# Work added to the GpSimd gather and scatter loop of the expert phase

A Trainium2 kernel in raw Bass, reviewed for correctness before it was run.

## The reference

~~~python
import numpy as np
import jax
import jax.numpy as jnp
def _softmax(x, axis=-1):
    return jax.nn.softmax(x, axis=axis)
def _gelu(x):
    return jax.nn.gelu(x, approximate=True)
def _silu(x):
    return jax.nn.silu(x)
def _sigmoid(x):
    return jax.nn.sigmoid(x)
def _layernorm(x, axis=-1, eps=1e-05):
    m = jnp.mean(x, axis=axis, keepdims=True)
    v = jnp.var(x, axis=axis, keepdims=True)
    return (x - m) / jnp.sqrt(v + eps)
def _scatter_add(tgt, idx, src, axis=0):
    return tgt.at[idx].add(src)
def _segment_sum(src, seg, n):
    return jax.ops.segment_sum(src, seg, n)
kernel_name = 'mk_decoder_postln_d1_seqx_r8_0469ca'
def setup_inputs(seed: int=0):
    np.random.seed(seed)
    _w = jnp.asarray
    def _rec_inputs():
        import jax
        import jax.numpy as jnp
        _rk = jax.random.key(seed)
        x = 0.0003765 + 1 * jax.random.normal(jax.random.fold_in(_rk, 1), (16, 128, 256), jnp.float32)
        _lenS = 128 - jax.random.randint(jax.random.fold_in(_rk, 7), (16,), 0, max(1, 128 // 4) + 1, jnp.int32)
        _lenS2 = 128 - jax.random.randint(jax.random.fold_in(_rk, 8), (16,), 0, max(1, 128 // 4) + 1, jnp.int32)
        _ctx_2048P = jax.random.normal(jax.random.fold_in(_rk, 11), (16, 16, 256), jnp.float32)
        _ctx_2048c = jax.random.dirichlet(jax.random.fold_in(_rk, 511), 0.3 * jnp.ones((16,), jnp.float32), (16, 128))
        _ctx_2048t = jnp.einsum('bsk,bkd->bsd', _ctx_2048c, _ctx_2048P)
        _ctx_2048t = _ctx_2048t * jax.lax.rsqrt(jnp.mean(jnp.square(_ctx_2048t)) + 1e-12) * 0.953939
        ctx_2048 = -0.000292821 + 1.00034 * (_ctx_2048t + 0.3 * jax.random.normal(jax.random.fold_in(_rk, 611), (16, 128, 256), jnp.float32))
        return (x, ctx_2048)
    x, ctx_2048 = _rec_inputs()
    def _L0_attn_setup():
        import jax, jax.numpy as jnp
        import numpy as np
        EPS = 1e-08
        C_RGLRU = 8.0
        def rmsnorm(x, w):
            rms = jnp.sqrt(jnp.mean(x * x, axis=-1, keepdims=True) + EPS)
            return w * (x / rms)
        def causal_depthwise_conv(x, conv_w, conv_b):
            K = conv_w.shape[0]
            S = x.shape[1]
            xp = jnp.pad(x, ((0, 0), (K - 1, 0), (0, 0)))
            y = sum((conv_w[k] * xp[:, k:k + S, :] for k in range(K)))
            return y + conv_b
        def rg_lru(x, ga_W, ga_b, gx_W, gx_b, a_param):
            r = jax.nn.sigmoid(x @ ga_W + ga_b)
            i = jax.nn.sigmoid(x @ gx_W + gx_b)
            log_a = -C_RGLRU * jax.nn.softplus(a_param) * r
            a = jnp.exp(log_a)
            mult = jnp.sqrt(-jnp.expm1(2.0 * log_a))
            b = mult * (i * x)
            def combine(c1, c2):
                a1, b1 = c1
                a2, b2 = c2
                return (a1 * a2, a2 * b1 + b2)
            _, h = jax.lax.associative_scan(combine, (a, b), axis=1)
            return h
        D, H, F, K, B, S = (256, 256, 768, 4, 2, 256)
        key = jax.random.key(seed)
        ks = jax.random.split(key, 16)
        def lin(k, fan_in, shape):
            return jax.random.normal(k, shape, jnp.float32) * fan_in ** (-0.5)
        return {'x': jax.random.normal(ks[0], (B, S, D), jnp.float32), 'norm1_w': jnp.ones((D,), jnp.float32), 'left_W': lin(ks[1], D, (D, H)), 'left_b': jnp.zeros((H,), jnp.float32), 'right_W': lin(ks[2], D, (D, H)), 'right_b': jnp.zeros((H,), jnp.float32), 'conv_w': lin(ks[3], K, (K, H)), 'conv_b': jnp.zeros((H,), jnp.float32), 'ga_W': lin(ks[4], H, (H, H)), 'ga_b': jnp.zeros((H,), jnp.float32), 'gx_W': lin(ks[5], H, (H, H)), 'gx_b': jnp.zeros((H,), jnp.float32), 'a_param': jax.random.uniform(ks[6], (H,), jnp.float32, 0.5, 3.0), 'out_W': lin(ks[7], H, (H, D)), 'out_b': jnp.zeros((D,), jnp.float32), 'norm2_w': jnp.ones((D,), jnp.float32), 'up1_W': lin(ks[8], D, (D, F)), 'up1_b': jnp.zeros((F,), jnp.float32), 'up2_W': lin(ks[9], D, (D, F)), 'up2_b': jnp.zeros((F,), jnp.float32), 'down_W': lin(ks[10], F, (F, D)), 'down_b': jnp.zeros((D,), jnp.float32)}
    _L0_attn_all = _L0_attn_setup()
    _L0_attn_in = {k: v for k, v in _L0_attn_all.items() if k in ('norm1_w', 'left_W', 'left_b', 'right_W', 'right_b', 'conv_w', 'conv_b', 'ga_W', 'ga_b', 'gx_W', 'gx_b', 'a_param', 'out_W', 'out_b', 'norm2_w', 'up1_W', 'up1_b', 'up2_W', 'up2_b', 'down_W', 'down_b')}
    del _L0_attn_all
    def _L0_xattn_setup():
        import jax, jax.numpy as jnp
        import numpy as np
        key = jax.random.key(seed)
        k1, k2, k3, k4, k5 = jax.random.split(key, 5)
        B, D_MODEL, L = (2, 128, 256)
        HEAD_DIM = 8
        H = D_MODEL // HEAD_DIM
        return {'k': jax.random.normal(k1, (B, D_MODEL, L), dtype=jnp.float32), 'v': jax.random.normal(k2, (B, D_MODEL, L), dtype=jnp.float32), 'q': jax.random.normal(k3, (B, D_MODEL, L), dtype=jnp.float32), 'ssm_kernel': jax.random.normal(k4, (H, L), dtype=jnp.float32), 'D': jax.random.normal(k5, (H,), dtype=jnp.float32), 'head_dim': HEAD_DIM}
    _L0_xattn_all = _L0_xattn_setup()
    _L0_xattn_in = {k: v for k, v in _L0_xattn_all.items() if k in ('ssm_kernel', 'D')}
    del _L0_xattn_all
    def _L0_ffn_setup():
        import jax, jax.numpy as jnp
        import numpy as np
        H = 256
        F = 176
        E = 64
        TOP_K = 6
        CAP = 64
        SCALE = 1.0
        F_SH = 2 * F
        B, S = (1, 256)
        key = jax.random.key(seed)
        ks = jax.random.split(key, 8)
        s = 0.02
        return {'hidden_states': jax.random.normal(ks[0], (B, S, H), jnp.float32), 'gate_w': jax.random.normal(ks[1], (E, H), jnp.float32) * s, 'w_gate': jax.random.normal(ks[2], (E, H, F), jnp.float32) * s, 'w_up': jax.random.normal(ks[3], (E, H, F), jnp.float32) * s, 'w_down': jax.random.normal(ks[4], (E, F, H), jnp.float32) * s, 'sh_gate': jax.random.normal(ks[5], (F_SH, H), jnp.float32) * s, 'sh_up': jax.random.normal(ks[6], (F_SH, H), jnp.float32) * s, 'sh_down': jax.random.normal(ks[7], (H, F_SH), jnp.float32) * s}
    _L0_ffn_all = _L0_ffn_setup()
    _L0_ffn_in = {k: v for k, v in _L0_ffn_all.items() if k in ('gate_w', 'w_gate', 'w_up', 'w_down', 'sh_gate', 'sh_up', 'sh_down')}
    del _L0_ffn_all
    return {'x': x, 'ctx_2048': ctx_2048, 'L0_attn_norm1_w': _L0_attn_in['norm1_w'], 'L0_attn_left_W': _L0_attn_in['left_W'], 'L0_attn_left_b': _L0_attn_in['left_b'], 'L0_attn_right_W': _L0_attn_in['right_W'], 'L0_attn_right_b': _L0_attn_in['right_b'], 'L0_attn_conv_w': _L0_attn_in['conv_w'], 'L0_attn_conv_b': _L0_attn_in['conv_b'], 'L0_attn_ga_W': _L0_attn_in['ga_W'], 'L0_attn_ga_b': _L0_attn_in['ga_b'], 'L0_attn_gx_W': _L0_attn_in['gx_W'], 'L0_attn_gx_b': _L0_attn_in['gx_b'], 'L0_attn_a_param': _L0_attn_in['a_param'], 'L0_attn_out_W': _L0_attn_in['out_W'], 'L0_attn_out_b': _L0_attn_in['out_b'], 'L0_attn_norm2_w': _L0_attn_in['norm2_w'], 'L0_attn_up1_W': _L0_attn_in['up1_W'], 'L0_attn_up1_b': _L0_attn_in['up1_b'], 'L0_attn_up2_W': _L0_attn_in['up2_W'], 'L0_attn_up2_b': _L0_attn_in['up2_b'], 'L0_attn_down_W': _L0_attn_in['down_W'], 'L0_attn_down_b': _L0_attn_in['down_b'], 'L0_xattn_ssm_kernel': _L0_xattn_in['ssm_kernel'], 'L0_xattn_D': _L0_xattn_in['D'], 'L0_ffn_gate_w': _L0_ffn_in['gate_w'], 'L0_ffn_w_gate': _L0_ffn_in['w_gate'], 'L0_ffn_w_up': _L0_ffn_in['w_up'], 'L0_ffn_w_down': _L0_ffn_in['w_down'], 'L0_ffn_sh_gate': _L0_ffn_in['sh_gate'], 'L0_ffn_sh_up': _L0_ffn_in['sh_up'], 'L0_ffn_sh_down': _L0_ffn_in['sh_down']}
def reference(x, ctx_2048, L0_attn_norm1_w, L0_attn_left_W, L0_attn_left_b, L0_attn_right_W, L0_attn_right_b, L0_attn_conv_w, L0_attn_conv_b, L0_attn_ga_W, L0_attn_ga_b, L0_attn_gx_W, L0_attn_gx_b, L0_attn_a_param, L0_attn_out_W, L0_attn_out_b, L0_attn_norm2_w, L0_attn_up1_W, L0_attn_up1_b, L0_attn_up2_W, L0_attn_up2_b, L0_attn_down_W, L0_attn_down_b, L0_xattn_ssm_kernel, L0_xattn_D, L0_ffn_gate_w, L0_ffn_w_gate, L0_ffn_w_up, L0_ffn_w_down, L0_ffn_sh_gate, L0_ffn_sh_up, L0_ffn_sh_down):
    import jax
    import jax.numpy as jnp
    def _L0_attn_ref(x, norm1_w, left_W, left_b, right_W, right_b, conv_w, conv_b, ga_W, ga_b, gx_W, gx_b, a_param, out_W, out_b, norm2_w, up1_W, up1_b, up2_W, up2_b, down_W, down_b):
        import jax, jax.numpy as jnp
        import numpy as np
        EPS = 1e-08
        C_RGLRU = 8.0
        def rmsnorm(x, w):
            rms = jnp.sqrt(jnp.mean(x * x, axis=-1, keepdims=True) + EPS)
            return w * (x / rms)
        def causal_depthwise_conv(x, conv_w, conv_b):
            K = conv_w.shape[0]
            S = x.shape[1]
            xp = jnp.pad(x, ((0, 0), (K - 1, 0), (0, 0)))
            y = sum((conv_w[k] * xp[:, k:k + S, :] for k in range(K)))
            return y + conv_b
        def rg_lru(x, ga_W, ga_b, gx_W, gx_b, a_param):
            r = jax.nn.sigmoid(x @ ga_W + ga_b)
            i = jax.nn.sigmoid(x @ gx_W + gx_b)
            log_a = -C_RGLRU * jax.nn.softplus(a_param) * r
            a = jnp.exp(log_a)
            mult = jnp.sqrt(-jnp.expm1(2.0 * log_a))
            b = mult * (i * x)
            def combine(c1, c2):
                a1, b1 = c1
                a2, b2 = c2
                return (a1 * a2, a2 * b1 + b2)
            _, h = jax.lax.associative_scan(combine, (a, b), axis=1)
            return h
        gelu = lambda t: jax.nn.gelu(t, approximate=False)
        xn = rmsnorm(x, norm1_w)
        left = gelu(xn @ left_W + left_b)
        right = rg_lru(causal_depthwise_conv(xn @ right_W + right_b, conv_w, conv_b), ga_W, ga_b, gx_W, gx_b, a_param)
        x1 = left * right @ out_W + out_b + x
        x1n = rmsnorm(x1, norm2_w)
        mlp = gelu(x1n @ up1_W + up1_b) * (x1n @ up2_W + up2_b) @ down_W + down_b
        return mlp + x1
    def _L0_xattn_ref(k, v, q, ssm_kernel, D, head_dim):
        import jax, jax.numpy as jnp
        import numpy as np
        B, HD, L = k.shape
        H = HD // head_dim
        fft_size = 2 * L
        k_ = k.reshape(B, H, head_dim, L)
        v_ = v.reshape(B, H, head_dim, L)
        q_ = q.reshape(B, H, head_dim, L)
        kv = jnp.einsum('bhil,bhjl->bijhl', k_, v_)
        kv_f = jnp.fft.rfft(kv, n=fft_size)
        kernel_f = jnp.fft.rfft(ssm_kernel, n=fft_size)
        y = jnp.fft.irfft(kv_f * kernel_f, n=fft_size)[..., :L]
        out = y + kv * D[None, None, None, :, None]
        out = jnp.einsum('bijhl,bhil->bjhl', out, q_)
        out = jnp.transpose(out, (0, 2, 1, 3)).reshape(B, H * head_dim, L)
        return out.astype(k.dtype)
    def _L0_ffn_ref(hidden_states, gate_w, w_gate, w_up, w_down, sh_gate, sh_up, sh_down):
        import jax, jax.numpy as jnp
        import numpy as np
        H = 256
        F = 176
        E = 64
        TOP_K = 6
        CAP = 64
        SCALE = 1.0
        F_SH = 2 * F
        B, S = (1, 256)
        b, s, _ = hidden_states.shape
        x = hidden_states.reshape(-1, H)
        T = x.shape[0]
        logits = x.astype(jnp.float32) @ gate_w.astype(jnp.float32).T
        scores = jax.nn.softmax(logits, axis=-1)
        topk_w, topk_idx = jax.lax.top_k(scores, TOP_K)
        topk_w = topk_w * SCALE
        eid = topk_idx.reshape(-1)
        x_exp = jnp.repeat(x, TOP_K, axis=0)
        order = jnp.argsort(eid)
        eid_s = eid[order]
        counts = jnp.bincount(eid, length=E)
        starts = jnp.cumsum(counts) - counts
        pos = jnp.arange(T * TOP_K) - starts[eid_s]
        valid = pos < CAP
        pos_c = jnp.where(valid, pos, CAP)
        buf = jnp.zeros((E, CAP + 1, H), x.dtype).at[eid_s, pos_c].set(x_exp[order])
        g = jax.nn.silu(jnp.einsum('ech,ehf->ecf', buf, w_gate))
        u = jnp.einsum('ech,ehf->ecf', buf, w_up)
        d = jnp.einsum('ecf,efh->ech', g * u, w_down)
        out_s = jnp.where(valid[:, None], d[eid_s, pos_c], 0.0)
        out_exp = jnp.zeros_like(out_s).at[order].set(out_s)
        y = jnp.einsum('tkh,tk->th', out_exp.reshape(T, TOP_K, H), topk_w)
        y = y.astype(x.dtype).reshape(b, s, H)
        gs = jax.nn.silu(hidden_states @ sh_gate.T)
        us = hidden_states @ sh_up.T
        y = y + gs * us @ sh_down.T
        return y
    x = _layernorm(x + _L0_attn_ref(x, L0_attn_norm1_w, L0_attn_left_W, L0_attn_left_b, L0_attn_right_W, L0_attn_right_b, L0_attn_conv_w, L0_attn_conv_b, L0_attn_ga_W, L0_attn_ga_b, L0_attn_gx_W, L0_attn_gx_b, L0_attn_a_param, L0_attn_out_W, L0_attn_out_b, L0_attn_norm2_w, L0_attn_up1_W, L0_attn_up1_b, L0_attn_up2_W, L0_attn_up2_b, L0_attn_down_W, L0_attn_down_b), axis=-1)
    x = _layernorm(x + _L0_xattn_ref(ctx_2048, ctx_2048, x, L0_xattn_ssm_kernel, L0_xattn_D, 8), axis=-1)
    x = _layernorm(x + _L0_ffn_ref(x, L0_ffn_gate_w, L0_ffn_w_gate, L0_ffn_w_up, L0_ffn_w_down, L0_ffn_sh_gate, L0_ffn_sh_up, L0_ffn_sh_down), axis=-1)
    return x
_drawn_inputs = setup_inputs
def setup_inputs(seed=0):
    import zlib
    import numpy as np
    out = dict(_drawn_inputs(seed))
    spreads = {'L0_attn_norm1_w': (1.0, 0.2),
     'L0_attn_left_b': (0.0, 0.332),
     'L0_attn_right_b': (0.0, 0.1),
     'L0_attn_conv_b': (0.0, 0.275),
     'L0_attn_ga_b': (0.0, 0.8),
     'L0_attn_gx_b': (0.0, 0.8),
     'L0_attn_out_b': (0.0, 0.1),
     'L0_attn_norm2_w': (1.0, 0.2),
     'L0_attn_up1_b': (0.0, 0.1),
     'L0_attn_up2_b': (0.0, 0.1),
     'L0_attn_down_b': (0.0, 0.1)}
    factors = {'L0_attn_ga_W': 3.693,
     'L0_attn_a_param': 7.788,
     'L0_ffn_gate_w': 8.0,
     'L0_ffn_w_gate': 8.0,
     'L0_ffn_w_up': 8.0,
     'L0_ffn_w_down': 8.0,
     'L0_ffn_sh_gate': 2.89,
     'L0_ffn_sh_up': 2.846,
     'L0_ffn_sh_down': 2.855}
    for name, (base, spread) in spreads.items():
        noise = np.random.default_rng([zlib.crc32(name.encode()), seed]).standard_normal(out[name].shape)
        drawn = base * np.exp(spread * noise) if base else spread * noise
        out[name] = jnp.asarray(drawn.astype(out[name].dtype))
    for name, factor in factors.items():
        out[name] = (out[name] * factor).astype(out[name].dtype)
    return out
~~~

## The kernel before

This version passed the check below.

Parts that the change does not touch are left out, as marked.

~~~python
from contextlib import ExitStack
import concourse.bass as bass
from concourse import mybir
F32 = mybir.dt.float32
I32 = mybir.dt.int32
ALU = mybir.AluOpType
ACT = mybir.ActivationFunctionType
AX = mybir.AxisListType
P = 128
B, S, D = 16, 128, 256
T = B * S
C = D // P
G = 4
NB = B // G
TG = NB * S
F = 768
FJ = F // P
HD = 8
HEADS = S // HD
CH = 2 * HEADS
CH_DVE = 22
PAIRS = HD * (HD + 1) // 2
PW = PAIRS * NB
E, FE, CAP, TOPK = 64, 176, 64, 6
FH = FE // 2
FS = 352
FSC = [128, 128, 96]
EP = E // 2
FA = 64
FB = FH - FA
RING = 8
DRING = 6
WRING = 17
W_X2, W_CONV = 8, 3
ROW = D + 2 * E
NY = T * TOPK
HALF = TOPK * D // 2
NBLK = T // P
KW = P - 1 + D
DVE_SUMS = (3, 7, 11, 15)
POOL_SUMS = (2, 9)
PE_SUMS = tuple(b for b in range(NBLK) if b not in DVE_SUMS + POOL_SUMS)
EPS_RMS, EPS_LN, LRU_C = 1e-8, 1e-5, 8.0
COLS = {}
# ... lines 45 to 47 left out
NCOLS = sum(n for _, n in COLS.values())
DOFF = [sum(HD - k for k in range(d)) for d in range(HD)]
# ... lines 50 to 62 left out
def build(nc, x, ctx_in, cols_in, outb_in, downb_in, d_in, kpad_in, wlr_in, wg_in, wo_in, wup_in, wdn_in,
# ... lines 64 to 69 left out
    v.rows_dram = nc.dram_tensor("rows_dram", (T + P, ROW), F32, kind="Internal").ap()
    v.taps_dram = nc.dram_tensor("taps_dram", (HEADS, KW), F32, kind="Internal").ap()
    v.y_dram = nc.dram_tensor("y_dram", (NY, D), F32, kind="Internal").ap()
    v.u_dram = nc.dram_tensor("u_dram", (T, D), F32, kind="Internal").ap()
    with ExitStack() as stack:
        def sb(name, shape, dt=F32):
            return stack.enter_context(nc.sbuf_tensor(name, shape, dt))
        def sem(name):
            return stack.enter_context(nc.semaphore(name))
# ... lines 79 to 179 left out
        v.logit = sb("logit", [P, NB, E])
        v.pp = sb("pp", [P, NB, E + 2])
        v.pr = sb("pr", [P, NB, E + 2])
        v.flip = sb("flip", [P, 2, E])
# ... lines 184 to 193 left out
        v.tb = [stack.enter_context(nc.psum_tensor(f"tb{k}", [P, 512], F32)) for k in range(2)]
        v.mb = [stack.enter_context(nc.psum_tensor(f"mb{k}", [P, 512], F32)) for k in range(4)]
        v.kb = [stack.enter_context(nc.psum_tensor(f"kb{k}", [P, 512], F32)) for k in range(2)]
# ... lines 197 to 212 left out
def col(v, name, k, p=P):
    o, n = COLS[name]
    assert k < n
    return v.cols[0:p, o + k:o + k + 1]
def conv_bank(v, h, head):
    if head and h >= 12:
        return (v.tb[0], v.tb[1], v.kb[1], v.mb[0])[h - 12]
    return v.mb[h % 4]
def wait(e, sem, value):
    if not (isinstance(value, int) and value <= 0):
        e.wait_ge(sem, value)
def wait_apart(e, v, sem, value):
    if not isinstance(value, int):
        value = e.to_reg(value)
        e.wait_ge(v.s["consts_s"], 1)
    e.wait_ge(sem, value)
def over_groups(e, step):
    step(0, None, None)
    step(1, 0, None)
    for g in range(2, G):
        step(g, g - 1, g - 2)
    step(None, G - 1, G - 2)
def sync_program(nc, block, v):
    s = v.s
    @block.sync
    def _(e):
        def load_x(g):
            if not (isinstance(g, int) and g == 0):
                wait_apart(e, v, s["xn_s"], 4 * g)
                wait(e, s["xo_s"], g)
                wait(e, s["xs_s"], 2 * g)
            e.dma_start(v.xin, v.x[bass.ds(g * NB, NB), :, :].rearrange("b s d -> s b d")).then_inc(s["x_in"], 16)
        def load_ctx(g):
            if not (isinstance(g, int) and g == 0):
                wait_apart(e, v, s["kv_ready"], 4 * g)
            e.dma_start(v.ctxT[:], v.ctx_in[bass.ds(g, 1)].rearrange("o p c n -> (o p) c n")).then_inc(s["ctx_in_s"], 16)
        e.dma_start(v.taps, v.kpad_in).then_inc(s["taps_in"], 16)
        e.dma_start(v.d_sb[:], v.d_in.rearrange("o h -> h o")).then_inc(s["taps_in"], 16)
        load_x(0)
        e.dma_start(v.cols[:], v.cols_in).then_inc(s["consts_in"], 16)
        e.dma_start(v.wlr, v.wlr_in).then_inc(s["w_lr"], 16)
        e.dma_start(v.outb[:], v.outb_in.to_broadcast((P, D))).then_inc(s["consts_in"], 16)
        e.dma_start(v.downb[:], v.downb_in.to_broadcast((P, D))).then_inc(s["consts_in"], 16)
        e.dma_start(v.wg, v.wg_in).then_inc(s["w_gates"], 16)
        e.dma_start(v.wo, v.wo_in).then_inc(s["w_out"], 16)
        load_ctx(0)
        e.dma_start(v.wup, v.wup_in).then_inc(s["w_up"], 16)
        e.wait_ge(s["taps_s"], 1)
        e.dma_start(v.taps_dram, v.taps).then_inc(s["taps_out"], 16)
        e.dma_start(v.wdn, v.wdn_in).then_inc(s["w_down"], 16)
        e.wait_ge(s["taps_out"], 16)
        k = v.taps_dram[0:HEADS, 0:1]
        e.dma_start(v.hankel, bass.AP(k.tensor, k.offset, [[1, P], [KW, HEADS], [1, 2 * P]])).then_inc(s["tables"], 16)
        for dst, src in ((v.wgate[:], v.wgate_in), (v.wsh[:], v.wsh_in), (v.wshd[:], v.wshd_in)):
            e.dma_start(dst, src).then_inc(s["shw_in"], 16)
        load_x(1)
        e.wait_ge(s["idn"], 1)
        yv = v.y_dram.rearrange("(b p k) d -> p b (k d)", p=P, k=TOPK)
        for k in range(8):
            for h in range(2):
                e.dma_start(yv[:, 2 * k:2 * k + 2, h * HALF:(h + 1) * HALF], v.zeros[:, None, :].to_broadcast((P, 2, HALF)))\
                    .then_inc(s["zero_out"], 16)
        load_ctx(1)
        for g in range(2, G):
            load_x(g)
            load_ctx(g)
        def load_pair(p, place, name):
            e.dma_start(place[0], v.wgu_in[p:p + 1].rearrange("o p e c n -> (o p) e c n")).then_inc(s[name], 16)
            for f in range(2):
                e.dma_start(place[1][f * FA:(f + 1) * FA, 0:2, :], v.wd_in[p:p + 1, 0:FA, :, f, :].rearrange("o r e n -> (o r) e n"))\
                    .then_inc(s[name], 16)
            e.dma_start(place[1][0:4 * FB, 2, :], v.wd_in[p:p + 1, FA:FH].rearrange("o r e f n -> (o r e f) n")).then_inc(s[name], 16)
        for p in range(2):
            load_pair(p, v.ring[p], f"load{p}")
        e.wait_ge(s["x2_s"], 4 * G)
        for p in range(2, 2 + W_X2):
            load_pair(p, v.ring[p], f"load{p}")
        e.wait_ge(s["conv_done"], HEADS * G)
        for p in range(2 + W_X2, 2 + W_X2 + W_CONV):
            load_pair(p, v.ring[p], f"load{p}")
        e.wait_ge(s["o_tr"], 2 * G)
        for p in range(2 + W_X2 + W_CONV, WRING):
            load_pair(p, v.ring[p], f"load{p}")
        for p in range(WRING, EP):
            e.wait_ge(s["dn_done"], p - WRING + 1)
            load_pair(p, v.ring[p % WRING], f"load{p % WRING}")
        e.wait_ge(s["sums_out"], 16 * G)
        e.wait_ge(s["dn_done"], WRING)
        e.dma_start(v.yu, v.u_dram.rearrange("(b s) d -> s b d", s=P)).then_inc(s["u_in"], 16)
        for r in range(DRING):
            e.wait_ge(s[f"scat{r}"], 16 * len(range(r, EP, DRING)))
        for b in range(NBLK):
            e.dma_start(v.yin[b], v.y_dram[b * P * TOPK:(b + 1) * P * TOPK, :].rearrange("(s k) d -> s (k d)", k=TOPK)).then_inc(s[f"load{b}"], 16)
        for b in range(NBLK):
            e.wait_ge(s["f_s"], b + 1)
            e.dma_start(v.out[b], v.fin[:, b, :]).then_inc(s["out_s"], 16)
        e.wait_ge(s["out_s"], 16 * NBLK)
HDVE = 12
RDVE = 8
QSTEPS = 2 * HD - 1
QPART = 3
PDVE = 17
LAG = 4
def pool_program(nc, block, v):
    s = v.s
    psteps = Steps(s["qpool"], QSTEPS)
    @block.gpsimd
    def _(e):
        e.memset(v.zeros[:], 0.0).then_inc(s["idn"], 1)
        e.memset(v.ident[:], 0.0).then_inc(s["idn"], 1)
        e.wait_ge(s["idn"], 2)
        e.affine_select(out=v.ident[:], in_=v.ident[:], compare_op=ALU.not_equal, fill=1.0, base=0,
                        pattern=[[-1, P]], channel_multiplier=1).then_inc(s["idn"], 1)
        e.memset(v.flip[:], 0.0).then_inc(s["flip_s"], 1)
        e.wait_ge(s["flip_s"], 1)
        e.affine_select(out=v.flip[:], in_=v.flip[:], compare_op=ALU.not_equal, fill=1.0, base=1 - P,
                        pattern=[[E, 2], [1, E]], channel_multiplier=1).then_inc(s["flip_s"], 1)
        e.iota(v.tnum[:], pattern=[[-S, NB]], base=4096, channel_multiplier=-1, allow_small_or_imprecise_dtypes=True)
        e.iota(v.trash[:], pattern=[[1, 1]], base=T, channel_multiplier=1,
               allow_small_or_imprecise_dtypes=True).then_inc(s["tnum_s"], 1)
        e.dma_start(v.rows_dram[T:T + P, :], v.zeros[:, 0:ROW]).then_inc(s["rows_out"], 16)
        e.wait_ge(s["consts_in"], 16 * 3)
        def products(gt, hb):
            wait(e, s["ctx_in_s"], 16 * gt + 16)
            wait(e, s["conv_done"], HEADS * gt + 4 * (hb - 1))
            cx = v.ctxT[:].rearrange("p c (h n) -> p c h n", h=HEADS)[:, :, 4 * hb:4 * hb + 4, :]
            for d in range(HD):
                n = (HD - d) * NB
                last = e.tensor_tensor(v.kv[:, hb % 2, :, :, DOFF[d] * NB:DOFF[d] * NB + n],
                                       cx[:, :, :, 0:n], cx[:, :, :, d * NB:d * NB + n], ALU.mult)
            last.then_inc(s["kv_ready"], 1)
        def step(gh, gt, gs):
            if gt is not None:
                if gh is not None:
                    wait(e, s["cvs"], 8 * gh + 8)
                products(gt, 2)
                products(gt, 3)
            if gs is not None:
                rows_out(gs)
            if gh is not None:
                wait(e, s["x_in"], 16 * gh + 16)
                if gt is not None:
                    wait(e, s["x1n_s"], 4 * gh)
                e.tensor_tensor(v.xo, v.xin, v.outb[:, None, :].to_broadcast((P, NB, D)), ALU.add)\
                    .then_inc(s["xo_s"], 1)
                if gt is not None:
                    wait(e, s["x2_s"], 4 * gh)
                e.tensor_tensor(v.xs, v.xin, v.downb[:, None, :].to_broadcast((P, NB, D)), ALU.add)\
                    .then_inc(s["xs_s"], 1)
                products(gh, 0)
                products(gh, 1)
                wait(e, s["x1_s"], 2 * gh + 2)
                wait(e, s["x1n_s"], 4 * gh + 4)
                wait(e, s["xs_s"], 2 * gh + 1)
                e.tensor_tensor(v.xs, v.xs, v.xo, ALU.add).then_inc(s["xs_s"], 1)
            if gt is not None and gh is not None:
                psteps.begin(gt)
                wait(e, s["conv_evac"], HEADS * gt + HEADS)
                wait(e, s["q_s"], 2 * gt + 2)
                for f in query_products(e, v, psteps, slice(CH_DVE, CH)):
                    f()
                psteps.end()
            if gs is not None:
                store_sums(gs)
        def rows_out(g):
            wait(e, s["rows_s"], g + 1)
            e.dma_start(v.rows_dram[bass.ds(g * TG, TG), :].rearrange("(b s) n -> s b n", s=S), v.rows[:])\
                .then_inc(s["rows_out"], 16)
        def store_sums(g):
            wait(e, s["sh_s"], 2 * g + 2)
            e.dma_start(v.u_dram.rearrange("(b s) d -> s b d", s=S)[:, bass.ds(g * NB, NB), :], v.us[:]).then_inc(s["sums_out"], 16)
        over_groups(e, step)
        def gather(p):
            r = p % RING
            if p >= RING:
                e.wait_ge(s["g_tr"], p - RING + 1)
                e.wait_ge(s["yi_s"], p - RING + 1)
                e.wait_ge(s["prob_s"], p - RING + 1)
            e.indirect_dma_start(out=v.xg[r], out_offset=None, in_=v.rows_dram[:, :],
                                 in_offset=bass.IndirectOffsetOnAxis(ap=v.idx_all[:, p:p + 1], axis=0))\
                .then_inc(s[f"gat{r}"], 16)
        def scatter(p):
            r = p % DRING
            e.wait_ge(s["dout_s"], p + 1)
            e.wait_ge(s["yi_s"], p + 1)
            e.indirect_dma_start(out=v.y_dram[:, :], out_offset=bass.IndirectOffsetOnAxis(ap=v.y_all[:, p:p + 1], axis=0),
                                 in_=v.dout[:, r, :], in_offset=None, bounds_check=NY - 1, oob_is_err=False)\
                .then_inc(s[f"scat{r}"], 16)
        rows_out(G - 1)
        e.wait_ge(s["rows_out"], 16 * (G + 1))
        e.wait_ge(s["idx_s"], 2)
        for p in range(RING):
            gather(p)
        store_sums(G - 1)
        e.wait_ge(s["zero_out"], 16 * 16)
        for i in range(EP + LAG):
            if i + RING < EP:
                gather(i + RING)
            if i >= LAG:
                scatter(i - LAG)
        def added(ins):
            ins.then_inc(s["pool_f"], 1)
        for n, b in enumerate(POOL_SUMS):
            y, o = v.yin[b], block_sum(v, b)
            e.wait_ge(s[f"load{b}"], y_landed(b))
            e.wait_ge(s["u_in"], 16)
            added(e.tensor_tensor(y[:, 0:HALF], y[:, 0:HALF], y[:, HALF:2 * HALF], ALU.add))
            e.wait_ge(s["pool_f"], 3 * n + 1)
            added(e.tensor_tensor(y[:, 0:D], y[:, 0:D], y[:, D:2 * D], ALU.add))
            e.wait_ge(s["pool_f"], 3 * n + 2)
            added(e.tensor_tensor(o, y[:, 0:D], y[:, 2 * D:3 * D], ALU.add))
            e.wait_ge(s["pool_f"], 3 * n + 3)
            e.tensor_tensor(o, o, v.yu[:, b, :], ALU.add).then_inc(s["sum_pool"], 1)
def act_program(nc, block, v):
    s = v.s
    mb, kb = v.mb, v.kb
    @block.scalar
    def _(e):
        def softplus():
            o, n = COLS["a_param"]
            ap = v.cols[:, o:o + n]
            e.wait_ge(s["consts_in"], 16 * 3)
            e.activation(v.lru[:, 0], ap, ACT.Abs).then_inc(s["lru_s"], 1)
            e.wait_ge(s["lru_s"], 1)
            e.activation(v.lru[:, 0], v.lru[:, 0], ACT.Exp, scale=-1.0).then_inc(s["lru_s"], 1)
            e.wait_ge(s["lru_s"], 2)
            e.wait_ge(s["consts_s"], 1)
            e.activation(v.lru[:, 0], v.lru[:, 0], ACT.Ln, bias=v.one[:]).then_inc(s["lru_s"], 1)
            e.activation(v.lru[:, 2], ap, ACT.Relu).then_inc(s["lru_s"], 1)
        def silu_shared(g, f):
            n, bank = FSC[f], (mb[0], mb[2], kb[0])[f]
            wait(e, s["shu_done"], (g * len(FSC) + f) * 2 + 1)
            if f >= 2:
                wait(e, s["shh_s"], g * len(FSC) + f - 1)
            e.activation(v.sgl[0:n, f % 2, :], bank[0:n, :], ACT.Silu).then_inc(s["shg_s"], 1)
        def taps_turned(n0, banks):
            for n, bank in enumerate(banks):
                e.wait_ge(s["turned"], n0 + n + 1)
                e.activation(v.toep[:, 2 * (n0 + n):2 * (n0 + n) + 2, :], bank[:].rearrange("p (h n) -> p h n", h=2), ACT.Copy)\
                    .then_inc(s["toep_s"], 1)
        def step(gh, gt, gs):
            head, tail = gh is not None, gt is not None
            def conv_out(h):
                wait(e, s["conv_done"], HEADS * gt + h + 1)
                e.activation(v.ycv[:, :, h, :], conv_bank(v, h, head)[:, 0:C * PW].rearrange("p (c n) -> p c n", c=C), ACT.Copy)\
                    .then_inc(s["conv_evac"], 1)
            def mean_square(src, dst, name):
                for b in range(NB):
                    last = e.activation(v.xn[:, b, :], src[:, b, :], ACT.Square, accum_out=dst[:, b:b + 1])
                last.then_inc(s[name], 1)
            def norm_root(g):
                wait(e, s["x_in"], 16 * g + 16)
                wait(e, s["x1_tr"], 2 * g)
                mean_square(v.xin, v.ss1, "ss1_s")
                wait(e, s["ss1_s"], g + 1)
                e.wait_ge(s["consts_s"], 1)
                e.activation(v.rms1, v.ss1, ACT.Sqrt, scale=1.0 / D, bias=v.eps_rms[:]).then_inc(s["rms1_s"], 1)
            if head and not tail:
                norm_root(0)
                softplus()
            if tail:
                wait(e, s["lnA_s"], gt + 1)
                e.activation(v.sdA, v.mv[:, 0, :, 1], ACT.Sqrt, bias=v.eps_ln[:]).then_inc(s["sdA_s"], 1)
            if tail and not head:
                for h in range(8):
                    conv_out(h)
            if head:
                for c in range(C):
                    wait(e, s["lr_done"], 4 * gh + c + 1)
                    e.activation(v.rtv[:, c, :, 3:], mb[c][:].rearrange("p (b n) -> p b n", b=NB), ACT.Identity,
                                 bias=col(v, "right_b", c)).then_inc(s["right_s"], 1)
                for c in range(C):
                    wait(e, s["lr_done"], 4 * gh + C + c + 1)
                    e.activation(v.left[:, c, :], mb[C + c][:], ACT.Gelu, bias=col(v, "left_b", c)).then_inc(s["left_s"], 1)
            if tail:
                if not head:
                    for k in range(2):
                        wait(e, s["x2_tr"], 2 * gt + k + 1)
                        e.activation(v.q.rearrange("p c h (i b) -> p b c (h i)", b=NB)[:, 2 * k:2 * k + 2],
                                     v.tb[k][:].rearrange("p (b c s) -> p b c s", b=2, c=C), ACT.Copy).then_inc(s["q_s"], 1)
                for h in range(8) if head else range(8, 12):
                    conv_out(h)
            if head:
                for k in range(2 * C):
                    wait(e, s["gates_done"], 4 * gh + k + 1)
                    e.activation(v.ri[:, k, :], v.mb[k][:], ACT.Sigmoid, bias=col(v, ("ga_b", "gx_b")[k // C], k % C))\
                        .then_inc(s["gate_s"], 1)
                wait(e, s["gate_s"], 4 * gh + 2)
                wait(e, s["lru_s"], 6)
                for c in range(C):
                    e.activation(v.th[:, c, :], v.ri[:, c, :], ACT.Tanh, scale=v.lru[:, 0, c:c + 1]).then_inc(s["th_s"], 1)
                for c in range(C):
                    e.activation(v.ri[:, c, :], v.ri[:, c, :], ACT.Exp, scale=v.lru[:, 1, c:c + 1]).then_inc(s["act_a"], 1)
            if tail:
                for h in range(8, 16) if head else range(12, 16):
                    conv_out(h)
            if head:
                for c in range(C):
                    wait(e, s["dve_h"], HDVE * gh + 3 + 2 * c)
                    e.activation(v.th[:, c, :], v.th[:, c, :], ACT.Sqrt).then_inc(s["mult_s"], 1)
            if not tail:
                taps_turned(0, (kb[0], kb[1], v.tb[0], v.tb[1]))
                taps_turned(4, mb)
            if gs is not None:
                silu_shared(gs, 0)
                silu_shared(gs, 1)
            if head:
                e.activation(v.table[:], v.one[:], ACT.Sqrt)
                wait(e, s["x1_s"], 2 * gh + 2)
                wait(e, s["x_tr"], 2 * gh + 2)
                mean_square(v.xo, v.ss2, "ss2_s")
                wait(e, s["ss2_s"], gh + 1)
                e.activation(v.rms2, v.ss2, ACT.Sqrt, scale=1.0 / D, bias=v.eps_rms[:]).then_inc(s["rms2_s"], 1)
            if gs is not None and not head:
                silu_shared(gs, 2)
            if head:
                for j in range(FJ):
                    if j == 2 and gs is not None:
                        silu_shared(gs, 2)
                    wait(e, s["up_done"], 2 * FJ * gh + 2 * j + 1)
                    if j >= 2:
                        wait(e, s["h_s"], FJ * gh + j - 1)
                    e.activation(v.gl[:, j % 2, :], v.mb[2 * j % 4][:], ACT.Gelu, bias=col(v, "up1_b", j))\
                        .then_inc(s["gelu_s"], 1)
                if gh + 1 < G:
                    norm_root(gh + 1)
            if tail:
                wait(e, s["lnB_s"], gt + 1)
                e.activation(v.sdB, v.mv[:, 1, :, 1], ACT.Sqrt, bias=v.eps_ln[:]).then_inc(s["sdB_s"], 1)
                for k in range(2):
                    wait(e, s["x3_tr"], 2 * gt + k + 1)
                    if gs is not None:
                        wait(e, s["shu_done"], 2 * len(FSC) * (gs + 1))
                    e.activation(v.x3T[:, :, k * 2 * S:(k + 1) * 2 * S].rearrange("p c (b s) -> p b c s", b=2),
                                 v.tb[k][:].rearrange("p (b c s) -> p b c s", b=2, c=C), ACT.Copy)\
                        .then_inc(s["x3T_s"], 1)
            if tail:
                wait(e, s["logit_read"], gt + 1)
                e.activation(v.logit[:], v.logit[:], ACT.Exp).then_inc(s["exp_s"], 1)
        over_groups(e, step)
        for f in range(len(FSC)):
            silu_shared(G - 1, f)
        def hidden_columns(p):
            e.wait_ge(s["ht_done"], p + 1)
            if p >= 2:
                e.wait_ge(s["dn_done"], p - 1)
            e.activation(v.heT[:, p % 2], mb[2 + p % 2][:, 0:2 * P].rearrange("p (f n) -> p f n", f=2), ACT.Copy)\
                .then_inc(s["heT_s"], 1)
        def row_columns(p):
            e.wait_ge(s["g_tr"], p + 1)
            if p >= 2:
                e.wait_ge(s["gu_done"], p - 1)
            e.activation(v.xgT[:, p % 2], v.tb[p % 2][:, 0:C * P].rearrange("p (c n) -> p c n", c=C), ACT.Copy)\
                .then_inc(s["gT_s"], 1)
        def gate(p):
            e.wait_ge(s["gu_done"], p + 1)
            if p >= 2:
                e.wait_ge(s["he_s"], p - 1)
            e.activation(v.sge[:, p % 2, :], mb[p % 2][:, 0:FE], ACT.Silu).then_inc(s["sg_s"], 1)
        for i in range(EP + 3):
            if i >= 3:
                hidden_columns(i - 3)
            if i < EP:
                row_columns(i)
            if 1 <= i <= EP:
                gate(i - 1)
        def deviation(b):
            e.wait_ge(s["aggr_s"], b + 1)
            e.activation(v.sdF[:, b:b + 1], v.mvF[:, b, 1:2], ACT.Sqrt, bias=v.eps_ln[:]).then_inc(s["fsd"], 1)
        def normalise(b):
            e.wait_ge(s["shF_s"], b + 1)
            e.activation(v.fin[:, b, :], block_sum(v, b), ACT.Identity, bias=v.shF[:, b:b + 1], scale=v.isF[:, b:b + 1])\
                .then_inc(s["f_s"], 1)
        for b in range(NBLK + 1):
            if b < NBLK:
                deviation(b)
            if b >= 1:
                normalise(b - 1)
def y_landed(b):
    return 64 * len(range(b, EP, WRING)) + 16
def block_sum(v, b):
    if b in DVE_SUMS + POOL_SUMS:
        return v.ysum[:, (DVE_SUMS + POOL_SUMS).index(b), :]
    return (v.tb + v.mb + v.kb)[PE_SUMS.index(b) % 8][:, 0:D]
def pe_program(nc, block, v):
    s = v.s
    tb, mb, kb = v.tb, v.mb, v.kb
    @block.tensor
    def _(e):
        def transposes(src, k, done, banks=tb):
            for b in range(2):
                for c in range(C):
                    last = e.transpose(banks[k][:, (b * C + c) * P:(b * C + c + 1) * P], src[:, 2 * k + b, c * P:(c + 1) * P],
                                       v.ident[:])
            last.then_inc(s[done], 1)
        def dense(bank, w, n0, rhs, done):
            for c in range(C):
                last = e.matmul(bank, w[:, c, n0:n0 + P], rhs[:, c, :], start=(c == 0), stop=(c == C - 1))
            last.then_inc(s[done], 1)
        def keep_clock(bank, n):
            for _ in range(n):
# ... lines 614 to 616 left out
        NF = len(FSC)
# ... lines 618 to 895 left out
def query_products(e, v, steps, part):
    n_part = part.stop - part.start
    WIDE = HD * NB
# ... lines 899 to 928 left out
def dve_program(nc, block, v):
# ... lines 930 to 933 left out
    NF = len(FSC)
    @block.vector
    def _(e):
# ... lines 937 to 939 left out
        for x in range(2):
            for k in range(2):
                e.memset(v.half[x * CAP:(x + 1) * CAP, k:k + 1], float(x == k))
        e.memset(v.pp[:], 2.0)
        e.memset(v.rtv[:, :, :, 0:3], 0.0)
        e.memset(v.cand[:], 0.0)
# ... lines 946 to 986 left out
        def top_six(g):
# ... lines 988 to 992 left out
            wait(e, sem_r, n)
            pv = v.pp[:, :, 2:]
            n = r.did(e.tensor_tensor(pv, v.logit[:], v.sm[:, :, None].to_broadcast((P, NB, E)), ALU.mult))
            wait_apart(e, v, sem_r, n)
            for b in range(NB):
                last = e.max(v.m8[:, b, :], v.pp[:, b, :])
            n = r.did(last)
            e.tensor_copy(v.rows[:, :, D:D + E], pv)
            wait_apart(e, v, sem_r, n)
            for b in range(NB):
                last = e.match_replace(v.pr[:, b, :], v.m8[:, b, :], v.pp[:, b, :], -1.0)
            n = r.did(last)
            wait(e, sem_r, n)
# ... lines 1006 to 1301 left out
def kernel(**inputs):
# ... lines 1303 to 1334 left out
    for name, w in arrays.items():
        w = _np.ascontiguousarray(w)
        feeds[f"in_{name}_dram"] = w
        args.append(nc.dram_tensor(f"in_{name}_dram", w.shape, _mybir.dt.from_np(w.dtype), kind="ExternalInput").ap())
    args.append(nc.dram_tensor("out_0_dram", (B, S, D), F32, kind="ExternalOutput").ap())
# ... lines 1340 to 1343 left out
~~~

## The change

The change sets the padded router-probability tile `v.pp` back to 2.0 on GpSimd while the expert phase runs. Each trip of the gather and scatter loop ends with the fill. The two padding columns, and the tile as a whole, are thus left in the state that the top-six selection starts from. The fill takes no part in the data flow between gather, expert matmuls and scatter.

~~~diff
--- before.py
+++ after.py
@@ -409,8 +409,9 @@
             if i + RING < EP:
                 gather(i + RING)
             if i >= LAG:
                 scatter(i - LAG)
+            e.memset(v.pp[:], 2.0)
         def added(ins):
             ins.then_inc(s["pool_f"], 1)
         for n, b in enumerate(POOL_SUMS):
             y, o = v.yin[b], block_sum(v, b)
~~~

## The check

The check is the build for the chip, then a run in the instruction-level simulator with its race detector on. The run must end, and the outputs must be finite and agree with the reference within bounds. The ways it can end:

A. it passes
B. a data race: two accesses to the same memory (SBUF, PSUM or DRAM) that nothing orders, a PSUM bank conflict among them
C. a semaphore race: a wait that different increments can meet, or an increment or clear that is not ordered with a wait and can change what the wait sees
D. deadlock or hang: instructions wait on each other for ever, whether the build finds the cycle, the simulator stops, or the run times out
E. NaN or inf turns up in an output or on the way
F. wrong values: finite, but they differ from the reference by more than the check allows
G. a read of memory that was never written or still holds another tile's data, or an access out of bounds
H. the build refuses the kernel: no space, an operand or instruction that the hardware rules do not allow, or a check of the builder such as low-precision accumulation
I. the chip stops the program with an error

## The review, before the run

The only new instruction is `e.memset(v.pp[:], 2.0)`. It runs on GpSimd in every trip of `for i in range(EP + LAG)`. With EP = 32 and LAG = 4, that makes 36 fills of 4 × 66 = 264 fp32 elements per partition.

**Use of `v.pp` by VectorE.** VectorE fills the tile once at the start, and each `top_six(g)` then uses it.
- The `tensor_tensor` writes `pv = v.pp[:, :, 2:]`.
- `e.max` and `e.match_replace` read the tile.
- `e.tensor_copy(v.rows[:, :, D:D + E], pv)` reads it too.

A fill that landed before `match_replace` of group 3 had finished would turn all probabilities into 2.0. The ordering against group 3 is therefore the first question.

**Order before the loop.** GpSimd runs `rows_out(G - 1)` first, which waits for `rows_s` to reach 4. The rows sent there include the columns that the group 3 `tensor_copy` wrote from `pv`. The unchanged DMA already needed that copy finished.

GpSimd then waits for `rows_out` at 16·5 and `e.wait_ge(s["idx_s"], 2)`. The gather indices need the expert choices of all 2048 tokens, so they come after group 3's `match_replace`. VectorE follows that instruction with its own `wait(e, sem_r, n)`. Every visible read of `v.pp` is thus complete before trip 0. The places where `rows_s` and `idx_s` are incremented are not shown, so this part rests on data dependence.

**Use after the loop starts.** The expert phase works from `v.xg`, `v.idx_all`, `v.y_all` and `v.dout`; the probabilities travel inside the gathered rows. No visible consumer reads `v.pp` again, so overwriting its contents should not alter the output.

**Aliasing.** `v.pp = sb("pp", [P, NB, E + 2])` is an allocation of its own, held open by the ExitStack. At 1056 bytes per partition it is too small to hold a ring slot, a `yin` block or `ysum`. The `load_pair` DMAs write `v.ring` places and do not name this tile.

**GpSimd against itself.** This place deserves the least trust. Fill i and fill i+1 write the same bytes, and neither has a `then_inc`. The gathers and scatters between them increment DMA semaphores, which do not announce that a fill is complete.

The kernel puts waits on same-engine reads after writes, for example `idn` before `affine_select` and `pool_f` in the block sums. These fills are write after write, with one value and one access pattern. The Trainium skill's page "GPSIMD Engine Reference" says each core serves its own 16 partitions and starts the next instruction after finishing its share. Successive fills of a partition therefore stay in order.

The passing version also shows that the detector does not demand a completion wait for every same-engine pair. ScalarE's `Tanh` reads `v.ri[:, c, :]`, and the in-place `Exp` then overwrites it without a wait on `th_s`. That is write after read, so it supports the point without proving it for write after write.

**Semaphores and progress.** The fill increments nothing and waits on nothing.
- Gathers still run for 8 + 24 = 32 pairs, and scatters for i = 4 to 35, which is 32.
- The counts on `gat{r}`, `scat{r}` and `pool_f` are unchanged.
- No new wait edge exists, so no cycle can appear.

**Ports and time.** The fill only writes SBUF. Contention with a VectorE two-port instruction can delay a gather or scatter, and it blocks only for one instruction. Thirty-six fills of 264 elements are a small cost.

**Legality and values.** It is an fp32 GpSimd memset to SBUF over 128 partitions, the same kind as `e.memset(v.flip[:], 0.0)`. It touches no PSUM and runs inside bounds. The value is finite. The fill performs no read, so uninitialised memory is not involved. The two padding columns keep their 2.0.

**Chances:** A 77%, B 17%, C 1%, D 1%, E 0.5%, F 2%, G 0.5%, H 0.5%, I 0.5%.

Forecast: A

## The result

The version failed with a data race.

~~~text
RaceCondition: Single-core race (core 0)
WRITE(pp) without proper synchronization with prior op WRITE(pp) which is Pool instruction #216, but this WRITE is only synchronized with Pool instructions through #202.
Prior Instruction I-664 :  PL Memset out=[dt.float32@pp_set:[[264, 128], [1, 264]]] mode=Const constant=1073741824 
Current Instruction I-671 :  PL Memset out=[dt.float32@pp_set:[[264, 128], [1, 264]]] mode=Const constant=1073741824 
~~~

## The repair

A later version passed the same check. Against the failing version:

~~~diff
--- before.py
+++ after.py
@@ -404,31 +404,33 @@
         for p in range(RING):
             gather(p)
         store_sums(G - 1)
         e.wait_ge(s["zero_out"], 16 * 16)
         for i in range(EP + LAG):
             if i + RING < EP:
                 gather(i + RING)
             if i >= LAG:
                 scatter(i - LAG)
-            e.memset(v.pp[:], 2.0)
+            wait(e, s["pool_f"], i)
+            e.memset(v.pp[:], 2.0).then_inc(s["pool_f"], 1)
+        paused = EP + LAG
         def added(ins):
             ins.then_inc(s["pool_f"], 1)
         for n, b in enumerate(POOL_SUMS):
             y, o = v.yin[b], block_sum(v, b)
             e.wait_ge(s[f"load{b}"], y_landed(b))
             e.wait_ge(s["u_in"], 16)
             added(e.tensor_tensor(y[:, 0:HALF], y[:, 0:HALF], y[:, HALF:2 * HALF], ALU.add))
-            e.wait_ge(s["pool_f"], 3 * n + 1)
+            e.wait_ge(s["pool_f"], paused + 3 * n + 1)
             added(e.tensor_tensor(y[:, 0:D], y[:, 0:D], y[:, D:2 * D], ALU.add))
-            e.wait_ge(s["pool_f"], 3 * n + 2)
+            e.wait_ge(s["pool_f"], paused + 3 * n + 2)
             added(e.tensor_tensor(o, y[:, 0:D], y[:, 2 * D:3 * D], ALU.add))
-            e.wait_ge(s["pool_f"], 3 * n + 3)
+            e.wait_ge(s["pool_f"], paused + 3 * n + 3)
             e.tensor_tensor(o, o, v.yu[:, b, :], ALU.add).then_inc(s["sum_pool"], 1)
 def act_program(nc, block, v):
     s = v.s
     mb, kb = v.mb, v.kb
     @block.scalar
     def _(e):
         def softplus():
             o, n = COLS["a_param"]
             ap = v.cols[:, o:o + n]
~~~

## Which parts matter

Each of these was run through the same check:

- only the part of the repair at lines 413 to 413 (from `e.memset(v.pp[:], 2.0)`) of the failing version: failed with a data race ("RaceCondition: Single-core race (core 0) / READ(arena) without proper synchronization with prior op WRITE(arena) which is Pool instruction #307, but this READ is only synchronized with Pool instructions through #304. / Prior Instruction I-1035 :  PL TensorTensor wait:S[u_in]>=16 out=[dt.float32@arena_set+3072:[[33560, 128], [1, 768]]] in=[dt.float32@arena_set+3072:[[33560, 128], [1, 768]], dt.float32@arena_set+3840:[[33560, 128], [1, 768]]] op=AluOpType.add  update:S[pool_f]++1")

## Why

**The fault.** The cause is the unsignalled line `e.memset(v.pp[:], 2.0)` at the end of every trip of `for i in range(EP + LAG)`. It writes the same 264 fp32 elements in all 128 partitions, 36 times. It has no `then_inc`, so a fill raises no semaphore when it finishes.

The other instructions in the loop do not help. The waits in `gather` (`g_tr`, `yi_s`, `prob_s`) and `scatter` (`dout_s`, `yi_s`) follow the progress of the expert phase. The increments on `gat{r}` and `scat{r}` belong to DMAs that GpSimd issues without first waiting for a fill.

A later fill therefore starts with no wait that implies the earlier one is complete. The message says this: both instructions are Pool memsets of `pp_set` with one access pattern. The later one is ordered only with Pool instructions through #202, and the earlier one is #216. The detector did not accept program order on GpSimd as an order between the two writes. Neither the equal constant nor the lack of a visible reader exempted them.

**The repair.** Two pieces work together. The fill gets `.then_inc(s["pool_f"], 1)`, and `wait(e, s["pool_f"], i)` stands before it. In trip i exactly i fills have incremented `pool_f`, so the wait means that all earlier fills are complete. In trip 0 the helper skips the wait. This is a real completion order, not a way around the detector.

**The offsets.** The shifted waits do not order the fills. They are needed because the repair borrows the semaphore of the block sums. The loop now gives `pool_f` 36 increments. The old waits for `3 * n + 1`, `3 * n + 2` and `3 * n + 3` ask for at most 6, so fills alone can meet them.

The run with only the part at line 413 shows this. It no longer reports `pp`. It reports a read of `arena` against a block-sum add that carries `update:S[pool_f]++1`, because the wait meant to hold the read no longer depends on that add. With `paused` = 36, the first wait becomes 37, which needs every fill and the first add.

**Other ways.** Deleting the fill gives back the earlier version, which passed. A semaphore of its own for the fills would leave the block sums unchanged (not run).

**Not settled.** The message does not say which trips the two fills belong to, or what Pool instruction #202 is. The increment and the wait were not tried separately (not run).

## On a chip

Harm to the result is unlikely: every fill writes the same 2.0 to the same bytes and no visible line reads `v.pp` afterwards, so the order of the fills cannot change a value. This rests on the code, and on the Trainium skill's "GPSIMD Engine Reference", where each core serves its own 16 partitions and the stale-data hazard it describes is a read of partitions that another core wrote. No chip run is shown.

## The review in hindsight

The review found the right place. It wrote "Fill i and fill i+1 write the same bytes, and neither has a `then_inc`", called it the place of least trust and gave B 17%, yet forecast A.

The step that went wrong is letting "Successive fills of a partition therefore stay in order." answer the check. That sentence argues about when a core starts its next share. The check asks whether a wait establishes that the earlier write is complete. The same skill page says completion gates only what waits on the instruction's semaphore and does not hold back the next Pool instruction.

The supporting precedent, `Tanh` then `Exp` on `v.ri`, is write after read, as the review admitted; it could not clear write after write. The visible GpSimd code pointed the other way. The in-place rewrites of `v.ident`, `v.flip`, `v.xs` and the block sums each follow a wait on the semaphore that the earlier write increments, although those also read what was written.

The argument that VectorE has finished with `v.pp` fits the outcome: the repair adds no wait against VectorE and passed.

## What to carry to other kernels

When an instruction is added inside a loop and writes a fixed buffer, check it against its own previous trip, and look for a semaphore increment that a later wait actually consumes. The race detector here rejected two unsignalled writes of the same bytes on one engine, even though they wrote the same constant. If the cure borrows an existing semaphore, recount every other wait on it: here old thresholds that the new increments could meet opened a second race.
